# A change to a kernel

A Trainium2 kernel in raw Bass. Each change is traced through the code before it is run; then its result is given, and at the end why.

## The inputs

From the reference program:

~~~python
kernel_name = 'mk_audio_tower_d4_tok_aud1d1024_r4_08eda1'
~~~

The reference program's inputs, by name, type and shape:

~~~text
x: float32 [16, 4000]
L0_tok_W_h: float32 [512, 32]
L0_tok_b_h: float32 [512]
L0_tok_W_o: float32 [256, 512]
L0_tok_b_o: float32 [256]
L0_tok_W_r: float32 [256, 32]
L0_tok_b_r: float32 [256]
L0_attn_gamma: float32 [256]
L0_attn_w_q: float32 [256, 128]
L0_attn_w_kv: float32 [256, 256]
L0_attn_w_out: float32 [128, 256]
L0_ffn_Wg: float32 [256, 8]
L0_ffn_bg: float32 [8]
L0_ffn_W1: float32 [8, 256, 256]
L0_ffn_b1: float32 [8, 256]
L0_ffn_W2: float32 [8, 256, 256]
L0_ffn_b2: float32 [8, 256]
L1_attn_time_maa_x: float32 [1, 1, 256]
L1_attn_time_maa_w: float32 [1, 1, 256]
L1_attn_time_maa_k: float32 [1, 1, 256]
L1_attn_time_maa_v: float32 [1, 1, 256]
L1_attn_time_maa_r: float32 [1, 1, 256]
L1_attn_time_maa_g: float32 [1, 1, 256]
L1_attn_time_maa_w1: float32 [256, 160]
L1_attn_time_maa_w2: float32 [5, 32, 256]
L1_attn_time_decay: float32 [1, 1, 256]
L1_attn_time_decay_w1: float32 [256, 64]
L1_attn_time_decay_w2: float32 [64, 256]
L1_attn_time_faaaa: float32 [16, 16]
L1_attn_W_r: float32 [256, 256]
L1_attn_W_k: float32 [256, 256]
L1_attn_W_v: float32 [256, 256]
L1_attn_W_g: float32 [256, 256]
L1_attn_W_o: float32 [256, 256]
L1_attn_ln_w: float32 [256]
L1_attn_ln_b: float32 [256]
L1_ffn_w_gate: float32 [768, 256]
L1_ffn_w_up: float32 [768, 256]
L1_ffn_w_down: float32 [256, 768]
L2_attn_Wq: float32 [256, 256]
L2_attn_bq: float32 [256]
L2_attn_Wk: float32 [256, 256]
L2_attn_bk: float32 [256]
L2_attn_Wv: float32 [256, 256]
L2_attn_bv: float32 [256]
L2_attn_Wo: float32 [256, 256]
L2_attn_bo: float32 [256]
L2_ffn_gate_w: float32 [16, 256]
L2_ffn_bias_e: float32 [16]
L2_ffn_up_w: float32 [16, 128, 256]
L2_ffn_down_w: float32 [16, 256, 128]
L2_ffn_shared_up: float32 [512, 256]
L2_ffn_shared_down: float32 [256, 512]
L3_attn_Lambda_real: float32 [128]
L3_attn_Lambda_imag: float32 [128]
L3_attn_C_real: float32 [256, 128]
L3_attn_C_imag: float32 [256, 128]
L3_attn_param_D: float32 [256]
L3_attn_ln_gamma: float32 [256]
L3_attn_ln_beta: float32 [256]
L3_ffn_router_w: float32 [8, 256]
L3_ffn_w1: float32 [8, 1024, 256]
L3_ffn_b1: float32 [8, 1024]
L3_ffn_w2: float32 [8, 256, 1024]
L3_ffn_b2: float32 [8, 256]
~~~

## The kernel

This version passes the check below. Parts that the changes do not touch are left out, as marked.

~~~python
from contextlib import ExitStack
import concourse.bass as bass
from concourse import mybir
F32 = mybir.dt.float32
I32 = mybir.dt.int32
BF16 = mybir.dt.bfloat16
ACT = mybir.ActivationFunctionType
ALU = mybir.AluOpType
AX = mybir.AxisListType
ds = bass.ds
SEQS = 16
SEQ = 250
C = 256
P = 128
KC = C // P
TT = 125
NT = SEQS * SEQ // TT
# ... lines 18 to 24 left out
class Steps:
    def __init__(self, eng, sem):
        self.eng, self.sem, self.base, self.k, self.turn, self.per = eng, sem, 0, 0, None, 0
    def then(self, ins):
# ... lines 29 to 31 left out
        self.eng.wait_ge(self.sem, value if self.turn is None else self.turn * self.per + value)
# ... lines 33 to 39 left out
class Core:
    def __init__(self, nc, ctx, dram, out):
        self.nc, self.ctx, self.dram, self.out, self.rows = nc, ctx, dram, out, None
# ... lines 43 to 47 left out
class Layer:
    def __init__(self, core, name):
        self.core, self.nc, self.name, self.stack = core, core.nc, name, ExitStack()
        self.sems = []
    def __enter__(self):
        self.stack.__enter__()
        return self
    def __exit__(self, *a):
        if self.sems and a[0] is None:
            with self.nc.Block() as block:
                @block.gpsimd
                def _(pool):
                    for sem in self.sems:
                        pool.sem_clear(sem)
        return self.stack.__exit__(*a)
    def sb(self, name, shape, dt=F32):
        return self.stack.enter_context(self.nc.sbuf_tensor(f"{self.name}_{name}", shape, dt))
    def ps(self, name, shape, dt=F32):
        return self.stack.enter_context(self.nc.psum_tensor(f"{self.name}_{name}", shape, dt))
    def sem(self, name):
        self.sems.append(self.stack.enter_context(self.nc.semaphore(f"{self.name}_{name}")))
        return self.sems[-1]
    def pool_dma_sem(self, name):
        return self.core.ctx.enter_context(self.nc.semaphore(f"{self.name}_{name}"))
def constants(core):
    nc, ident = core.nc, core.ident
    with Layer(core, "const") as L:
        filled = L.sem("filled")
        with nc.Block() as block:
            @block.gpsimd
            def _(pool):
                nc.gpsimd.memset(ident[:], 0.0).then_inc(filled, 1)
# ... lines 80 to 86 stand in the diff
        moments = L.sb("moments", [TT, 2, UT, 2])
        eps_var = L.sb("eps_var", [TT, 2, UT])
        power = L.sb("power", [TT, UT])
        rstd = L.sb("rstd", [TT, 2, UT])
        xn = L.sb("xn", [TT, 2, UT, C])
        turned = [L.ps(f"turned{s}", [P, KC, BANK]) for s in range(2)]
        steps = L.sem("steps")
        power_set = L.sem("power_set")
        var_ready = L.sem("var_ready")
        rstd_ready = L.sem("rstd_ready")
        xn_ready = L.sem("xn_ready")
        xn_free = L.sem("xn_free")
        out_ready = L.sem("out_ready")
        kept = L.sem("kept")
        rms = rms_gain is not None
        if rows is not None:
            got = L.sb("got", [TT, NT, C])
            arrived = [L.sem(f"arrived{u}") for u in range(NU)]
        with nc.Block() as block:
            @block.sync
            def _(sp):
                if rows is not None:
                    for u in range(NU):
                        sp.dma_start(got[:, u * UT:(u + 1) * UT, :],
                                     rows[u * UNIT:(u + 1) * UNIT, :].rearrange("(t p) c -> p t c", p=TT)).then_inc(arrived[u], 16)
                if beside is not None:
                    beside(sp)
            @block.vector
# ... lines 115 to 120 stand in the diff
                        dve.wait_ge(arrived[u], 16)
                        st.then(nc.vector.tensor_tensor(mine, got[:, u * UT:(u + 1) * UT, :], mine, ALU.add))
                    for t in range(UT):
                        ins = nc.vector.bn_stats(stats[:, s, t, :], h[:, ds(u * UT + t, 1), :])
                    st.then(ins)
                    dve.nop(nofuse=True)
                    for t in range(UT):
                        ins = nc.vector.bn_aggr(moments[:, s, t, :], stats[:, s, t, :])
                    st.then(ins)
                    ins = nc.vector.tensor_scalar(eps_var[:, s, :], moments[:, s, :, 1], LN_EPS, None, ALU.add)
                    if rms:
                        st.then(ins)
                        ins = nc.vector.scalar_tensor_tensor(out=eps_var[:, s, :], in0=eps_var[:, s, :], scalar=1e-24 / C,
                                                             in1=moments[:, s, :, 1], op0=ALU.mult, op1=ALU.max)
                    ins.then_inc(var_ready, 1)
                def normalise(u, s):
                    dve.wait_ge(rstd_ready, u + 1)
                    dve.nop(nofuse=True)
                    dve.wait_ge(xn_free, u + 1)
                    if keep is not None:
                        dve.nop(nofuse=True)
                        dve.wait_ge(kept, u + 1)
                    for t in range(UT):
                        ins = nc.vector.tensor_scalar(xn[:, s, t, :], h[:, ds(u * UT + t, 1), :].rearrange("p a c -> p (a c)"),
                                                      moments[:, s, t, 0:1], rstd[:, s, t:t + 1],
                                                      ALU.subtract, ALU.mult)
                    ins.then_inc(xn_ready, 1)
                measure(0, 0)
                if rows is None:
                    with dve.Fori(0, NU // 2 - 1) as i:
                        st.enter(i, 2 * (2 + (1 if rms else 0)))
                        for s in range(2):
                            measure(i * 2 + s + 1, 1 - s)
                            normalise(i * 2 + s, s)
                        st.leave(NU // 2 - 1)
                else:
                    for u in range(NU - 2):
                        measure(u + 1, (u + 1) % 2)
                        normalise(u, u % 2)
                measure(NU - 1, 1)
                normalise(NU - 2, 0)
# ... lines 162 to 167 stand in the diff
                with pool.Fori(0, NU // 2) as i:
                    for s in range(2):
                        u = i * 2 + s
                        pool.wait_ge(var_ready, u + 1)
                        nc.gpsimd.tensor_tensor(rstd[:, s, :], eps_var[:, s, :], power[:], ALU.pow).then_inc(rstd_ready, 1)
                        if keep is not None:
                            pool.wait_ge(xn_ready, u + 1)
                            nc.gpsimd.tensor_copy(keep[:, ds(u * UT, UT), :], xn[:, s, :, :]).then_inc(kept, 1)
            @block.tensor
            def _(pe):
                pe.sem_inc(xn_free, 2)
                with pe.Fori(0, NU // 2) as i:
                    for s in range(2):
                        u = i * 2 + s
                        pe.wait_ge(xn_ready, u + 1)
                        pe.wait_ge(out_ready, u + 1)
                        for t in range(UT):
                            for k in range(KC):
                                ins = nc.tensor.transpose(turned[s][:, k, t * TT:(t + 1) * TT],
                                                          xn[:, s, t, k * P:(k + 1) * P], ident[0:TT, 0:TT])
                        ins.then_inc(xn_free, 1)
            @block.scalar
            def _(act):
                act.sem_inc(out_ready, 2)
                with act.Fori(0, NU // 2) as i:
                    for s in range(2):
                        u = i * 2 + s
                        act.wait_ge(xn_free, u + 3)
                        for k in range(KC):
                            if rms:
                                ins = nc.scalar.activation(xT[:, k, ds(u * UNIT, UNIT)], turned[s][:, k, 0:UNIT],
                                                           ACT.Copy, scale=rms_gain[:, k:k + 1])
# ... lines 200 to 202 left out
def token_patches(core):
    nc, h, d, ident = core.nc, core.h, core.dram, core.ident
    hid_w, M = d["tok_wh"].shape[1], d["tok_wh"].shape[1] // P
    rows, mrows = d["tok_wr"].shape[0], d["tok_wh"].shape[0]
# ... lines 207 to 210 left out
    with Layer(core, "tok") as L:
        patch = L.sb("patch", [rows, TOK])
# ... lines 213 to 215 left out
        wr = L.sb("wr", [rows, C])
# ... lines 217 to 220 left out
        GROUPS = NB * BLOCK // P // SQUARES
# ... lines 222 to 227 left out
        step, decay, angle, turns, sine, half = (L.sb(n, [P, SEQ]) for n in ("step", "decay", "angle", "turns", "sine", "half"))
# ... lines 229 to 245 left out
        with nc.Block() as block:
# ... lines 247 to 326 left out
            def _(act):
# ... lines 328 to 343 left out
                for u in range(NU):
# ... lines 345 to 352 left out
                    if u == 3:
                        act.wait_ge(args, 1)
                        nc.scalar.activation(decay[:], decay[:], ACT.Exp)
# ... lines 356 to 358 left out
            def _(dve):
# ... lines 360 to 376 left out
                def angles():
# ... lines 378 to 380 left out
                    V.tensor_scalar(decay[:], step[:], a, -1.0, ALU.mult, ALU.mult)
# ... lines 382 to 388 left out
                def terms():
# ... lines 390 to 392 left out
                    V.tensor_tensor(half[:], half[:], decay[:], ALU.mult)
                    st.then(V.tensor_tensor(sine[:], sine[:], decay[:], ALU.mult))
# ... lines 395 to 434 left out
def route(core, name, xT, v, wg, bg, pick, beside=None):
    nc, ident = core.nc, core.ident
    E = v.shape[2]
    with Layer(core, name) as L:
# ... lines 439 to 441 left out
        before = L.sb("before", [TT, E, E])
# ... lines 443 to 453 left out
        n_loads = 1 + (bg is not None) + pick.loads
        with nc.Block() as block:
            @block.sync
            def _(sp):
                sp.dma_start(wg_sb[:], wg).then_inc(loaded, 16)
                if bg is not None:
                    sp.dma_start(bg_sb[:], bg).then_inc(loaded, 16)
                pick.load(sp, work, loaded)
                if beside is not None:
                    beside.on_sp(sp)
            @block.gpsimd
            def _(pool):
# ... lines 466 to 469 left out
                if beside is not None:
                    beside.on_pool(pool)
            @block.tensor
            def _(pe):
# ... lines 474 to 488 left out
                if beside is not None:
                    beside.on_pe(pe)
            @block.scalar
            def _(act):
                act.wait_ge(loaded, 16 * n_loads)
                for u in range(NU):
# ... lines 495 to 497 left out
                    if bg is not None:
# ... lines 499 to 505 left out
                if beside is not None:
                    beside.on_act(act)
# ... lines 508 to 526 left out
class PickTop1:
# ... lines 528 to 532 left out
    def load(self, sp, w, loaded):
# ... lines 534 to 537 left out
def experts(core, name, xT, sel, n_experts, tiles, w1, w2):
    nc, h = core.nc, core.h
    slots = 2
    with Layer(core, name) as L:
# ... lines 542 to 560 left out
        with nc.Block() as block:
            @block.sync
            def _(sp):
                def load(e, s, turn):
                    for dst, src in ((w1_sb[s], w1), (w2_sb[s], w2)):
                        sp.dma_start(dst[:].rearrange("p a b -> p (a b)"), src[ds(e, 1)].rearrange("a p n -> p (a n)")).then_inc(w_ready[s], 16)
                for s in range(slots):
                    load(s, s, 0)
                with sp.Fori(1, n_experts // slots) as pair:
                    for s in range(slots):
                        sp.wait_ge(hid_used, (pair * slots + s - 1) * (NU * tiles) + 2)
                        load(pair * slots + s, s, pair)
# ... lines 573 to 636 left out
class PickTop2:
# ... lines 638 to 640 left out
    def buffers(self, L, E):
        return dict(gt=L.sb("gt", [TT, NT * E, E]), ge=L.sb("ge", [TT, NT * E, E]), rank=self.ranks or L.sb("rank", [TT, NT, E]),
                    top=L.sb("top", [TT, NT]), fall=L.sb("fall", [TT, NT, E]), grown=L.sb("grown", [TT, NT, E]),
                    keep=L.sb("keep", [TT, NT, E]), total=L.sb("total", [TT, NT]))
    def load(self, sp, w, loaded):
# ... lines 646 to 648 left out
    def run(self, nc, dve, st, v, before, w, asked, answered):
# ... lines 650 to 654 left out
        st.then(nc.vector.tensor_scalar(w["keep"][:], w["rank"][:], 1.5, None, ALU.is_lt))
        dve.wait_ge(answered, 1)
        st.then(nc.vector.tensor_tensor(v[:], w["grown"][:], w["keep"][:], ALU.mult))
# ... lines 658 to 660 left out
class PickGrouped:
    asks_act, on_logits, loads = False, ACT.Sigmoid, 1
    GROUPS, SCALE = 4, 2.5
    def __init__(self, bias):
        self.bias = bias
    def buffers(self, L, E):
        G = self.GROUPS
        return dict(gt=L.sb("gt", [TT, NT * E, E]), ge=L.sb("ge", [TT, NT * E, E]), rank=L.sb("rank", [TT, NT, E]),
                    ggt=L.sb("ggt", [TT, NT * G, G]), gge=L.sb("gge", [TT, NT * G, G]), grank=L.sb("grank", [TT, NT, G]),
                    biased=L.sb("biased", [TT, NT, E]), bias=L.sb("bias", [TT, E]), hi=L.sb("hi", [TT, NT * G, 2]),
                    lo=L.sb("lo", [TT, NT * G, 2]), first=L.sb("first", [TT, NT, G]), second=L.sb("second", [TT, NT, G]),
                    runner=L.sb("runner", [TT, NT, G]), total=L.sb("total", [TT, NT]), gbefore=L.sb("gbefore", [TT, G, G]))
    def load(self, sp, w, loaded):
        sp.dma_start(w["bias"][:], self.bias.broadcast_to([TT, self.bias.shape[1]])).then_inc(loaded, 16)
    def run(self, nc, dve, st, v, before, w, asked, answered):
        E, G = v.shape[2], self.GROUPS
        n = E // G
        biased, hi, lo = w["biased"][:], w["hi"][:], w["lo"][:]
        wide = [TT, NT, E]
        nc.vector.tensor_copy(w["gbefore"][:], before[:, 0:G, 0:G])
        st.then(nc.vector.tensor_tensor(biased, v[:], w["bias"][:].unsqueeze(1).broadcast_to(wide), ALU.add))
        b4 = biased.rearrange("p t (g a b) -> p (t g) a b", g=G, a=2)
# ... lines 683 to 692 left out
        in_group = w["grank"][:].rearrange("p t g -> p (t g)").unsqueeze(2).broadcast_to([TT, NT * G, n])
        b3 = biased.rearrange("p t (g n) -> p (t g) n", g=G)
# ... lines 695 to 704 left out
        self.nc, self.h, self.xT, self.w1, self.w2 = core.nc, core.h, xT, w1, w2
# ... lines 706 to 777 left out
def grouped_experts(core):
    d = core.dram
    E, tiles = d["f2_w1"].shape[0], d["f2_w2"].shape[2] // C
    with Layer(core, "f2") as L:
        xT = L.sb("xT", [P, KC, TOK])
        sel = L.sb("sel", [TT, NT, E])
        layer_norm(core, "f2ln", xT)
        with Layer(core, "f2sh") as LS:
            shared = SharedExpert(core, LS, xT, d["f2_s1"][0], d["f2_s2"][0])
            route(core, "f2rt", xT, sel, d["f2_wg"], None, PickGrouped(d["f2_bias"]), beside=shared)
# ... lines 788 to 800 left out
def routed_layer(core, name, n_picked, pick, w1, b1, w2, b2, wg, bg):
# ... lines 802 to 810 left out
    with Layer(core, name) as L:
# ... lines 812 to 820 left out
        with Layer(core, name + "p") as LP:
            xT = LP.sb("xT", [P, KC, TOK])
            keep = LP.sb("keep", [TT, NT, C])
# ... lines 824 to 839 left out
            layer_norm(core, name + "ln", xT, keep=keep, beside=start_loads)
            store = StoreRows([(x_rows.rearrange("(t p) c -> p t c", p=TT), keep[:])], rows_stored)
            route(core, name + "rt", xT, sel, wg, bg, pick(ranks), beside=store)
# ... lines 843 to 848 left out
        core.rows = None if adding else y_rows
# ... lines 850 to 854 left out
        before = L.sb("before", [TT, TT])
# ... lines 856 to 864 left out
        first = L.sb("first", [TT, E])
# ... lines 866 to 983 left out
        xT = L.sb("xT", [P, 2, KC, P])
# ... lines 985 to 1136 left out
def softmax_attention(core):
    nc, h, ident, d = core.nc, core.h, core.ident, core.dram
    HEADS, HD, HALF = 16, 16, SEQ // 2
    ROWS, G = 4, 4
    SCORE = float(C) ** -0.5
    with Layer(core, "a2") as L:
        xT = L.sb("xT", [P, KC, TOK])
# ... lines 1144 to 1154 left out
        def load(sp):
# ... lines 1156 to 1160 left out
        layer_norm(core, "a2ln", xT, beside=load)
# ... lines 1162 to 1168 left out
        q = L.sb("q", [P, 2, G, SEQ])
        k = L.sb("k", [P, 2, G, SEQ])
        v = L.sb("v", [HALF, 2, 2, HEADS, 2 * HD])
        top = L.sb("top", [HALF, 2, 2, ROWS, 2 * HD])
        probsT = L.sb("probsT", [HALF, 2, ROWS, 2, SEQ])
        o = L.sb("o", [P, G, SEQ])
# ... lines 1175 to 1177 left out
        s_ps = L.ps("s_ps", [P, ROWS, 2, BANK // 2])
# ... lines 1179 to 1190 left out
        def over_turns(eng, turn, st=None, steps_of_turn=0):
            turn(0, 0, first=True)
            with eng.Fori(0, SEQS // 2 - 1) as i:
                if st is not None:
# ... lines 1195 to 1197 left out
                if st is not None:
# ... lines 1199 to 1202 left out
        with nc.Block() as block:
# ... lines 1204 to 1232 left out
            def _(pe):
# ... lines 1234 to 1245 left out
                def score(s, g):
                    for a in range(2):
                        for m in range(ROWS):
                            rows = slice(32 * m, 32 * m + 32)
                            ins = nc.tensor.matmul(s_ps[0:HALF, m, a, 0:SEQ], q[rows, s, g, a * HALF:(a + 1) * HALF],
                                                   k[rows, s, g, :], start=True, stop=True)
# ... lines 1252 to 1258 left out
                def score_transposed(s, g):
                    for a in range(2):
                        for m in range(ROWS):
                            rows = slice(32 * m, 32 * m + 32)
                            ins = nc.tensor.matmul(transposed_scores(m // 2)[:, m % 2, a, 0:SEQ],
                                                   k[rows, s, g, a * HALF:(a + 1) * HALF], q[rows, s, g, :], start=True, stop=True)
                            if a == 1 and m % 2 == 1:
                                ins.then_inc(st_ready, 1)
                def mix(s, g):
                    for a in range(2):
                        for m in range(ROWS):
                            rows = slice(32 * m, 32 * m + 32)
                            ins = nc.tensor.matmul(o_ps[rows, g % 2, 0:SEQ], v[:, s, a, 4 * g + m, :], probsT[:, g % 2, m, a, :],
                                                   start=(a == 0), stop=(a == 1), skip_group_check=True)
                    ins.then_inc(av_done, 1)
                def to_tokens(a):
                    for g in range(G):
# ... lines 1276 to 1496 left out
def taylor_attention(core):
    nc, h, ident, d = core.nc, core.h, core.ident, core.dram
    HEADS, HD, HALF = 8, 16, SEQ // 2
    ROWS = 4
    HC = HEADS * HD
    SCALE, DEN_EPS = float(HD) ** -0.5, 1e-5
    with Layer(core, "a0") as L:
        xT = L.sb("xT", [P, KC, TOK])
# ... lines 1505 to 1515 left out
        def load(sp):
# ... lines 1517 to 1519 left out
        layer_norm(core, "a0ln", xT, rms_gain=gamma, beside=load)
# ... lines 1521 to 1532 left out
        s_ps = [L.ps(f"s_ps{m}", [HALF, 2, BANK // 2]) for m in range(ROWS)]
# ... lines 1534 to 1541 left out
        def over_turns(eng, turn, st=None, steps_of_turn=0):
            turn(0, 0, first=True)
            with eng.Fori(0, SEQS // 2 - 1) as i:
                if st is not None:
# ... lines 1546 to 1548 left out
                if st is not None:
# ... lines 1550 to 1553 left out
        with nc.Block() as block:
# ... lines 1555 to 1566 left out
            def _(pe):
# ... lines 1568 to 1579 left out
                def score(s, e):
                    for kh in range(2):
                        for m in range(ROWS):
                            rows = slice(32 * m, 32 * m + 32)
                            ins = nc.tensor.matmul(s_ps[m][:, kh, 0:SEQ], k[rows, s, e, kh * HALF:(kh + 1) * HALF],
                                                   q[rows, s, :], start=True, stop=True)
                            if kh == 1:
                                ins.then_inc(s_ready, 1)
                def mix(s, e):
                    for kh in range(2):
                        for m in range(ROWS):
                            rows = slice(32 * m, 32 * m + 32)
                            ins = nc.tensor.matmul(o_ps[rows, e, 0:SEQ], v[:, s, kh, head(e, m), :], square[:, head(e, m), kh, :],
# ... lines 1593 to 1617 left out
                def turn(b, s, first=False, last=False):
# ... lines 1619 to 1632 left out
                    pe.wait_ge(square_ready, b * HEADS + ROWS)
# ... lines 1634 to 1655 left out
            def _(act):
                def squares(b, e):
                    for m in range(ROWS):
                        act.wait_ge(s_ready, b * HEADS + ROWS * e + m + 1)
# ... lines 1660 to 1729 left out
def token_norm(core, name, u, gain, shift, load, loaded, n_loaded):
    nc, h = core.nc, core.h
    with Layer(core, name) as L:
# ... lines 1733 to 1744 left out
        with nc.Block() as block:
            @block.sync
            def _(sp):
                load(sp)
# ... lines 1749 to 1789 left out
def long_convolution(core):
    nc, h, d = core.nc, core.h, core.dram
    PAIRS = SEQS // 2
    with Layer(core, "a3") as L:
# ... lines 1794 to 1798 left out
        G = L.sb("G", [TT, 4, SEQ])
# ... lines 1800 to 1803 left out
        def load(sp):
            for dst, name in ((gain, "a3_gain"), (shift, "a3_shift"), (skip, "a3_skip")):
                sp.dma_start(dst[:], d[name].broadcast_to([TT, C])).then_inc(loaded, 16)
            for dst, name in ((F, "a3_F"), (G, "a3_G")):
# ... lines 1808 to 1810 left out
        token_norm(core, "a3ln", u, gain[:], shift[:], load, loaded, 16 * 3)
# ... lines 1812 to 1823 left out
        with nc.Block() as block:
            @block.tensor
            def _(pe):
# ... lines 1827 to 1836 left out
                def inverse(i):
# ... lines 1838 to 1841 left out
                    for s in range(2):
                        for slot in range(4):
                            ins = nc.tensor.matmul(y_ps[:, s, :, :], G[:, slot, s * TT:(s + 1) * TT], Y[:, slot, :, :],
# ... lines 1845 to 1933 left out
def quantised_mlp(core):
    nc, h, d = core.nc, core.h, core.dram
    I = d["f1_gate"].shape[1] * P
    M = I // P
    MH = M // 2
    with Layer(core, "f1") as L:
# ... lines 1940 to 1943 left out
        def load(sp):
# ... lines 1945 to 1972 left out
        with Layer(core, "f1x") as LX:
            xT = LX.sb("xT", [P, KC, TOK])
            layer_norm(core, "f1ln", xT, beside=load)
# ... lines 1976 to 2017 left out
            with Layer(core, "f1s") as LS:
# ... lines 2019 to 2024 left out
                def over_units(eng, turn, st=None, steps_of_turn=0):
                    for s in range(2):
                        turn(0, s, ahead=2)
                    with eng.Fori(1, NU - 1) as u:
                        if st is not None:
# ... lines 2030 to 2032 left out
                        if st is not None:
# ... lines 2034 to 2188 left out
def recurrent_mix(core):
    nc, h, d, ident = core.nc, core.h, core.dram, core.ident
    HN, MIX, TM, TD = 16, 5, 32, 64
    LONG, HALF, ROWS = 256, 128, 4
    SPANS = [2 << n for n in range(7)]
    N, MASKED, TAKES = len(SPANS), 4, 6
    GN_EPS = 1e-5 * 64
    with Layer(core, "m1") as L:
        xT = L.sb("xT", [P, KC, TOK])
        w1 = L.sb("w1", [P, KC, MIX * TM])
        w2a = L.sb("w2a", [P, C])
        w2b = L.sb("w2b", [TM, C])
        mx = L.sb("mx", [P, KC])
        mf = L.sb("mf", [P, MIX, KC])
        tdecay = L.sb("tdecay", [P, KC])
        td1 = L.sb("td1", [P, KC, TD])
        td2 = L.sb("td2", [TD, C])
        bonus = L.sb("bonus", [P, KC])
        wr, wk, wv, wg, wo = (L.sb(n, [P, KC, C]) for n in ("wr", "wk", "wv", "wg", "wo"))
        ln_w = L.sb("ln_w", [P, KC])
        ln_b = L.sb("ln_b", [P, KC])
        same = L.sb("same", [P, P])
        half = L.sb("half", [P, 2])
        inside = L.sb("inside", [P, MASKED, 64], I32)
        mean16 = L.sb("mean16", [P, P])
        loads = [(w1, "m1_w1"), (w2a, "m1_w2a"), (w2b, "m1_w2b"), (mx, "m1_mx"), (mf, "m1_mf"), (tdecay, "m1_tdecay"),
                 (td1, "m1_td1"), (td2, "m1_td2"), (bonus, "m1_bonus"), (wr, "m1_wr"), (wk, "m1_wk"), (wv, "m1_wv"),
                 (wg, "m1_wg"), (wo, "m1_wo"), (ln_w, "m1_lnw"), (ln_b, "m1_lnb"), (same, "m1_same"), (half, "m1_half"),
                 (inside, "m1_inside")]
        all_loaded = 16 * len(loads)
        loaded = L.sem("loaded")
# ... lines 2220 to 2249 stand in the diff
        const, xs_ready, xf_ready, spans_ready, level_ready = (L.sem(n) for n in "const xs_ready xf_ready spans_ready level_ready".split())
        (t5_made, mix_made, td1_made, k_made, td2_made, v_made, r_made, g_made, own_made, near_made, turned, a_made, av_done,
         mean_made, var_made, out_made) = (L.sem(n) for n in
            ("t5_made mix_made td1_made k_made td2_made v_made r_made g_made own_made near_made turned a_made av_done "
             "mean_made var_made out_made").split())
        (t5_ready, tw_ready, k_ready, d_log, d_ready, v_ready, r_ready, g_ready, vt_ready, a_act, sq_ready, std_ready) = (
            L.sem(n) for n in "t5_ready tw_ready k_ready d_log d_ready v_ready r_ready g_ready vt_ready a_act sq_ready std_ready".split())
        (xxx_ready, mixed_ready, prod_ready, a_dve, own_taken, near_taken, y_ready, yc_ready, z_ready, added, steps,
         pool_steps) = (
            L.sem(n) for n in
            "xxx_ready mixed_ready prod_ready a_dve own_taken near_taken y_ready yc_ready z_ready added steps pool_steps".split())
        def blocks(t, span):
            return t.rearrange("p (n two h) -> p n two h", two=2, h=span)
        def pair(t, i):
            return t.rearrange("p c (n two) -> p c n two", two=2)[:, :, :, i]
        def over_turns(turn):
            for b in range(SEQS):
                turn(b, b % 2, last=(b == SEQS - 1))
        def span_products(s, n):
            if n == 0:
                return decay[:].rearrange("p c t -> p (c t)")
            at = sum(KC * LONG >> m for m in range(1, n))
            return spans[:, s, at:at + (KC * LONG >> n)]
        with nc.Block() as block:
            @block.gpsimd
            def _(pool):
# ... lines 2276 to 2294 stand in the diff
                    span = 1 << n
# ... lines 2296 to 2301 stand in the diff
                    early = blocks(ks[:, s, :, :].rearrange("p c t -> p (c t)"), span)[:, :, 0, :]
                    G.tensor_tensor(early, early, over[:, :, 1:2].broadcast_to([P, count, span]), ALU.mult)
                    later = rm[:, s, :, :, :].rearrange("p e c (n two h) -> p e (c n) two h", two=2, h=span)[:, :, :, 1, :]
                    G.tensor_tensor(later, later, over[:, :, 0:1].unsqueeze(1).broadcast_to([P, 2, count, span]),
# ... lines 2306 to 2318 stand in the diff
                            grow(b + 1, 1 - s, 0)
                pool.wait_ge(const, 1)
# ... lines 2321 to 2327 stand in the diff
            @block.tensor
            def _(pe):
                def weights(w):
                    return [[w[:, i, c * P:(c + 1) * P] for i in range(KC)] for c in range(KC)]
                def stream(f):
                    return [xf[:, f, i, :] for i in range(KC)]
                def project(bank, lhs, rhs, done, rows=P):
                    for c in range(len(lhs)):
                        for i in range(len(rhs)):
                            ins = nc.tensor.matmul(bank[0:rows, c, 0:SEQ], lhs[c][i], rhs[i], start=(i == 0), stop=(i == len(rhs) - 1))
                    ins.then_inc(done, 1)
                A, B, C_, D = side[0], side[1], side[2], y_ps
                FRONT = ("t5", "mix01", "mix23", "td1", "k", "mix4", "td2", "r")
                def t5_front(b):
                    pe.wait_ge(xxx_ready, b + 1)
                    if b == 1:
                        pe.nop(nofuse=True)
                        pe.wait_ge(k_ready, 1)
                    if b == 2:
                        pe.nop(nofuse=True)
                        pe.wait_ge(vt_ready, 1)
                    if b > 2:
                        pe.nop(nofuse=True)
                        pe.wait_ge(added, b - 2)
                    for i in range(KC):
                        nc.tensor.matmul(A[:, 0, 0:SEQ], w1[:, i, 0:4 * TM], xxx[:, i, :], start=(i == 0), stop=(i == KC - 1))
                    for i in range(KC):
                        ins = nc.tensor.matmul(A[0:TM, 1, 0:SEQ], w1[:, i, 4 * TM:], xxx[:, i, :], start=(i == 0), stop=(i == KC - 1))
                    ins.then_inc(t5_made, 1)
                def mix_two(b, f):
                    if f == 0:
# ... lines 2359 to 2367 left out
                    else:
                        pe.wait_ge(mixed_ready, b * MIX + 2)
                    for c in range(KC):
                        for bank, m in ((B, f), (C_, f + 1)):
                            rows = slice(TM * m, TM * m + TM)
                            ins = nc.tensor.matmul(bank[:, c, 0:SEQ], w2a[rows, c * P:(c + 1) * P], t5[rows, 0, :], start=True, stop=True,
# ... lines 2374 to 2376 left out
                def mix_last(b):
                    pe.wait_ge(mixed_ready, b * MIX + 3)
                    project(B, [[w2b[:, c * P:(c + 1) * P]] for c in range(KC)], [t5[0:TM, 1, :]], mix_made)
                def td1_front(b):
                    pe.wait_ge(xf_ready, b * MIX + 1)
# ... lines 2382 to 2384 left out
                    project(D, [[td1[:, i, :] for i in range(KC)]], stream(0), td1_made, rows=TD)
# ... lines 2386 to 2388 left out
                def k_front(b):
                    pe.wait_ge(xf_ready, b * MIX + 2)
# ... lines 2391 to 2394 left out
                def r_front(b):
                    pe.wait_ge(xf_ready, b * MIX + 4)
                    pe.nop(nofuse=True)
                    pe.wait_ge(mixed_ready, b * MIX + 5)
# ... lines 2399 to 2404 left out
                def values(b):
                    pe.wait_ge(xf_ready, b * MIX + 3)
# ... lines 2407 to 2412 left out
                def gates(b):
                    pe.wait_ge(xf_ready, b * MIX + 5)
# ... lines 2415 to 2441 left out
                def diagonal(b, last=False):
# ... lines 2443 to 2446 left out
                    else:
                        pe.wait_ge(mixed_ready, (b + 1) * MIX + 4)
                    nc.tensor.matmul(C_[:].rearrange("p c t -> p (c t)"), same[:], ruk[:].rearrange("p c t -> p (c t)"),
                                     start=True, stop=True).then_inc(own_made, 1)
                def neighbours(b):
                    pe.wait_ge(own_taken, b + 1)
                    nc.tensor.matmul(C_[:, 0, :], same[:], rk[:].rearrange("p c t -> p (c t)"),
                                     start=True, stop=True).then_inc(near_made, 1)
# ... lines 2455 to 2464 left out
                def pairs(b, s, n):
                    span = SPANS[n]
                    pe.wait_ge(level_ready, b * N + n + 1)
# ... lines 2468 to 2475 left out
                    if span < HALF:
                        for j in range(2):
                            mine = slice(HALF * j, HALF * j + HALF)
                            for c in range(KC):
                                at = (j * KC + c) * HALF
                                for m in range(ROWS):
                                    rows = slice(32 * m, 32 * m + 32)
                                    right = rm[rows, s, :, c, mine].rearrange("p e (n two h) -> p e n two h", two=2, h=span)[:, :, :, 1, :]
                                    ins = nc.tensor.matmul(a_ps[:, m, at:at + HALF], ks[rows, s, c, mine], right, start=True, stop=True,
                                                           skip_group_check=True)
                    else:
                        for c in range(KC):
                            for m in range(ROWS):
                                rows = slice(32 * m, 32 * m + 32)
                                ins = nc.tensor.matmul(a_ps[:, m, c * LONG:(c + 1) * LONG], ks[rows, s, c, 0:HALF],
                                                       rm[rows, s, :, c, HALF:LONG], start=True, stop=True, skip_group_check=True)
                    ins.then_inc(a_made, 1)
                def mix_near(b, s):
# ... lines 2494 to 2503 left out
                    for j in range(2):
                        for c in range(KC):
                            for e in range(2):
                                for m in range(ROWS):
                                    at = e * 256 + (4 * c + m) * 32
                                    nc.tensor.matmul(y_ps[32 * m:32 * m + 32, c, j * HALF:(j + 1) * HALF], v_tok[:, j, at:at + 32],
                                                     a[:, s, m * 8 + j * 4 + c * 2 + e, :], start=(j + c + e == 0), stop=False,
                                                     skip_group_check=True)
                def mix_far(b):
                    pe.wait_ge(a_act, b * TAKES + TAKES)
                    for c in range(KC):
                        for e in range(2):
                            for m in range(ROWS):
                                at = e * 256 + (4 * c + m) * 32
                                ins = nc.tensor.matmul(y_ps[32 * m:32 * m + 32, c, HALF:LONG], v_tok[:, 0, at:at + 32],
                                                       a_far[:, m, c * LONG + e * HALF:c * LONG + (e + 1) * HALF], start=False,
# ... lines 2520 to 2523 left out
                def turn(b, s, last=False):
                    for n in range(N):
# ... lines 2526 to 2558 left out
            def _(act):
                A = nc.scalar
                def turn_v(b):
                    act.wait_ge(turned, b + 1)
                    for j in range(2):
                        ins = A.copy(v_tok[:, j, :].rearrange("p (e x) -> p e x", e=2)[:, :, 0:256].rearrange("p e (m i) -> p e m i", i=32)[:, :, :, 0:HN],
                                     side[0][:, j, :].rearrange("p (m e i) -> p e m i", e=2, i=HN))
                    ins.then_inc(vt_ready, 1)
                def front(b, s, task):
# ... lines 2568 to 2575 left out
                    elif task == "k":
                        act.wait_ge(k_made, b + 1)
                        A.copy(ks[:, s, :, 0:SEQ], bank[:, :, 0:SEQ]).then_inc(k_ready, 1)
                    elif task == "td2":
                        act.wait_ge(td2_made, b + 1)
                        for c in range(KC):
                            ins = A.activation(decay[:, c, 0:SEQ], bank[:, c, 0:SEQ], ACT.Exp, bias=tdecay[:, c:c + 1])
                        ins.then_inc(d_log, 1)
                        act.wait_ge(d_log, b + 1)
                        A.activation(decay[:, :, 0:SEQ], decay[:, :, 0:SEQ], ACT.Exp, scale=-1.0).then_inc(d_ready, 1)
                    elif task == "r":
                        act.wait_ge(r_made, b + 1)
                        for e in range(2):
                            ins = A.activation(rm[:, s, e, :, 0:SEQ], bank[:, :, 0:SEQ], ACT.Copy, scale=half[:, e:e + 1])
# ... lines 2590 to 2596 left out
                def take_pairs(b, s, n):
                    act.wait_ge(a_made, b * N + n + 1)
                    for m in range(0, ROWS, 2):
# ... lines 2600 to 2613 left out
                def roots(b):
                    act.wait_ge(var_made, b)
                    A.activation(square[:], side[0][:, :, 0:SEQ], ACT.Sqrt, bias=gn_eps[:]).then_inc(std_ready, 1)
                ORDER = (("t5",), ("v", "squares"), ("g", "roots"), ("td1", "k"), ("td2", "vt", "r"), (), ())
                def turn(b, s, last=False):
                    for n in range(N):
# ... lines 2620 to 2628 left out
                                    dict(squares=squares, roots=roots)[task](b)
                            elif not last:
                                front(b + 1, 1 - s, task)
                act.wait_ge(const, 1)
                for task in ("t5", "td1", "k", "td2", "r"):
                    front(0, 0, task)
                over_turns(turn)
                squares(SEQS)
                roots(SEQS)
            @block.vector
            def _(dve):
                st = Steps(dve, steps)
                V = nc.vector
                def shift(b):
                    dve.wait_ge(xs_ready, b + 1)
                    st.then(V.tensor_tensor(xx[:], xs[:, :, 0:SEQ], xs[:, :, 1:SEQ + 1], ALU.subtract))
                    for c in range(KC):
                        ins = V.scalar_tensor_tensor(out=xxx[:, c, :], in0=xx[:, c, :], scalar=mx[:, c:c + 1],
                                                     in1=xs[:, c, 1:SEQ + 1], op0=ALU.mult, op1=ALU.add)
                    ins.then_inc(xxx_ready, 1)
                def scale_x(b, f):
                    dve.wait_ge(mix_made, b * MIX + f + 1)
                    if f >= 2 or b > 0:
                        dve.nop(nofuse=True)
                        dve.wait_ge(xf_ready, b * MIX + f - 1 if f >= 2 else b * MIX)
                    bank = (1, 2, 1, 2, 1)[f]
                    for c in range(KC):
                        ins = V.scalar_tensor_tensor(out=mixed[:, f % 2, c, :], in0=side[bank][:, c, 0:SEQ],
                                                     scalar=mf[:, f, c:c + 1], in1=xx[:, c, :], op0=ALU.add, op1=ALU.mult)
                    ins.then_inc(mixed_ready, 1)
                def begin(b, s):
                    dve.wait_ge(k_ready, b + 1)
                    dve.nop(nofuse=True)
                    dve.wait_ge(r_ready, b + 1)
                    for c in range(KC):
                        V.scalar_tensor_tensor(out=ruk[:, c, 0:SEQ], in0=side[1][:, c, 0:SEQ], scalar=bonus[:, c:c + 1],
                                               in1=ks[:, s, c, 0:SEQ], op0=ALU.mult, op1=ALU.mult)
                    V.tensor_tensor(rk[:, :, 0:SEQ // 2], pair(side[1][:, :, 0:SEQ], 1), pair(ks[:, s, :, 0:SEQ], 0),
                                    ALU.mult).then_inc(prod_ready, 1)
                def take_pairs(b, s, n):
                    dve.wait_ge(a_made, b * N + n + 1)
                    dve.nop(nofuse=True)
                    h = SPANS[n]
                    count = 64 // h
                    keep = inside[:, n, :].rearrange("p (n h) -> p n h", h=h).unsqueeze(1).broadcast_to([P, 16, count, h])
                    for m in range(0, ROWS, 2):
                        out = a[:, s, 8 * m:8 * m + 16, :].rearrange("p q (n two h) -> p q n two h", two=2, h=h)[:, :, :, 1, :]
                        got = a_ps[:, m:m + 2, :].rearrange("p m (q n h) -> p (m q) n h", n=count, h=h)
                        V.copy_predicated(out, keep, got).then_inc(a_dve, 1)
                def diagonal(b, s):
                    dve.wait_ge(v_ready, b + 1)
                    dve.nop(nofuse=True)
                    dve.wait_ge(own_made, b + 1)
                    if b > 0:
                        dve.nop(nofuse=True)
                        dve.wait_ge(y_ready, b)
                    V.tensor_tensor(own[:], side[2][:], v[:, s, :, :], ALU.mult).then_inc(own_taken, 1)
                def neighbours(b, s):
                    dve.wait_ge(near_made, b + 1)
                    V.tensor_tensor(near[:], side[2][:, 0, :].rearrange("p (c n) -> p c n", c=KC), pair(v[:, s, :, :], 0),
                                    ALU.mult).then_inc(near_taken, 1)
                    dve.wait_ge(near_taken, b + 1)
                    dve.nop(nofuse=True)
                    dve.wait_ge(own_taken, b + 1)
                    st.then(V.tensor_tensor(pair(own[:], 1), pair(own[:], 1), near[:], ALU.add))
                def collect(b):
                    dve.wait_ge(av_done, b)
                    V.tensor_tensor(y[:], y_ps[:, :, 0:SEQ], own[:, :, 0:SEQ], ALU.add).then_inc(y_ready, 1)
                def centre(b):
                    dve.wait_ge(mean_made, b)
                    V.tensor_tensor(y[:], y[:], side[0][:, :, 0:SEQ], ALU.subtract).then_inc(yc_ready, 1)
                def inverse(b):
                    dve.wait_ge(std_ready, b)
                    st.then(V.reciprocal(square[:], square[:]))
                def scale(b, s):
                    st.then(V.tensor_tensor(y[:], y[:], square[:], ALU.mult))
                    for c in range(KC):
                        ins = V.tensor_scalar(y[:, c, :], y[:, c, :], ln_w[:, c:c + 1], ln_b[:, c:c + 1], ALU.mult, ALU.add)
                    st.then(ins)
                    dve.nop(nofuse=True)
                    dve.wait_ge(g_ready, b)
                    V.tensor_tensor(y[:], y[:], g[:, s, :, :], ALU.mult).then_inc(z_ready, 1)
                def add(b):
                    dve.wait_ge(out_made, b)
                    mine = h[:, ds(b * 2 - 2, 2), :]
                    V.tensor_tensor(mine, side[0][0:TT, :, :], mine, ALU.add).then_inc(added, 1)
                def turn(b, s, last=False):
                    for n in range(N):
                        if n < MASKED:
                            take_pairs(b, s, n)
                        if n == 0 and b > 0:
                            collect(b)
                        if not last:
                            for f in ((), (0, 1), (2, 3), (4,), (), (), ())[n]:
                                scale_x(b + 1, f)
                        if n == 1 and b > 0:
                            centre(b)
                        if n == 3 and b > 0:
                            inverse(b)
                        if n == 4:
# ... lines 2729 to 2738 stand in the diff
                            add(b)
                dve.wait_ge(const, 1)
                shift(0)
                for f in range(MIX):
                    scale_x(0, f)
                begin(0, 0)
                shift(1)
                over_turns(turn)
                collect(SEQS)
                centre(SEQS)
                inverse(SEQS)
                scale(SEQS, 1)
                add(SEQS)
LAYERS = [token_patches, taylor_attention, top1_experts, recurrent_mix, quantised_mlp, softmax_attention, grouped_experts, long_convolution, top2_experts]
def tower(nc, dram, out):
    with ExitStack() as ctx:
        core = Core(nc, ctx, dram, out)
        constants(core)
        for layer in LAYERS:
            layer(core)
def layouts(a):
    import numpy as np
    def cm(w):
        return w.reshape(-1, P, w.shape[-1]).transpose(1, 0, 2)
    def columns(b):
        return b.reshape(-1, P).T
    def up(w):
        return w.reshape(w.shape[0], KC, P, -1).transpose(0, 2, 1, 3).reshape(w.shape[0], P, -1)
    def down(w):
        return w.reshape(w.shape[0], -1, P, w.shape[2]).transpose(0, 2, 1, 3).reshape(w.shape[0], P, -1)
# ... lines 2769 to 2852 left out
~~~

## The check

Each version is built for the chip and then run in the instruction-level simulator with its race detector on. The run must end, and the outputs must be finite and agree with the reference within bounds. A version can fail by a data race, a semaphore race, a deadlock, NaN or inf, wrong values, a read of memory that it has not written, or a refusal by the build. The simulator fills memory that was never written with NaN and refuses most reads of bytes that still belong to an earlier tile.

## Change 1, to the kernel above

~~~diff
--- before.py
+++ after.py
@@ -80,7 +80,7 @@
                 pool.wait_ge(filled, 1)
                 nc.gpsimd.affine_select(out=ident[:], in_=ident[:], compare_op=ALU.not_equal, fill=1.0,
                                         base=0, pattern=[[-1, P]], channel_multiplier=1)
-def layer_norm(core, name, xT, rms_gain=None, keep=None, beside=None, rows=None):
+def layer_norm(core, name, xT, rms_gain=None, keep=None, beside=None, rows=None, clears=None):
     nc, h, ident = core.nc, core.h, core.ident
     with Layer(core, name) as L:
         stats = L.sb("stats", [TT, 2, UT, 6])
@@ -115,6 +115,8 @@
             def _(dve):
                 st = Steps(dve, steps)
                 nc.vector.memset(power[:], -0.5).then_inc(power_set, 1)
+                if clears is not None:
+                    clears[1]()
                 def measure(u, s):
                     if rows is not None:
                         mine = h[:, u * UT:(u + 1) * UT, :]
@@ -162,6 +164,8 @@
                 normalise(NU - 1, 1)
             @block.gpsimd
             def _(pool):
+                if clears is not None:
+                    clears[0]()
                 pool.wait_ge(power_set, 1)
                 if keep is not None:
                     pool.sem_inc(kept, 2)
@@ -2220,30 +2224,38 @@
         def load(sp):
             for dst, name in loads:
                 sp.dma_start(dst[:], d[name]).then_inc(loaded, 16)
-        layer_norm(core, "m1ln", xT, beside=load, rows=core.rows)
         xs = L.sb("xs", [P, KC, SEQ + 1])
+        decay = L.sb("decay", [P, KC, LONG])
+        v = L.sb("v", [P, 2, KC, LONG])
+        ks = L.sb("ks", [P, 2, KC, LONG])
+        rm = L.sb("rm", [P, 2, 2, KC, LONG])
+        ruk = L.sb("ruk", [P, KC, LONG])
+        rk = L.sb("rk", [P, KC, HALF])
+        v_tok = L.sb("v_tok", [P, 2, 2 * 272])
+        a = L.sb("a", [P, 2, ROWS * 8, HALF])
+        gn_eps = L.sb("gn_eps", [P, 1])
+        def clear_on_pool():
+            for t in (xs, v, ks, rm, ruk, rk, v_tok):
+                nc.gpsimd.memset(t[:], 0.0)
+            nc.gpsimd.memset(a[:, 0, :, :], 0.0)
+            nc.gpsimd.memset(decay[:], 1.0)
+            nc.gpsimd.memset(gn_eps[:], GN_EPS)
+        def clear_on_dve():
+            nc.vector.memset(a[:, 1, :, :], 0.0)
+        layer_norm(core, "m1ln", xT, beside=load, rows=core.rows, clears=(clear_on_pool, clear_on_dve))
         xx = L.sb("xx", [P, KC, SEQ])
         xxx = L.sb("xxx", [P, KC, SEQ])
         t5 = L.sb("t5", [P, 2, SEQ])
         mixed = L.sb("mixed", [P, 2, KC, SEQ])
         xf = L.sb("xf", [P, MIX, KC, SEQ])
         tw = L.sb("tw", [TD, SEQ])
-        decay = L.sb("decay", [P, KC, LONG])
-        v = L.sb("v", [P, 2, KC, LONG])
         g = L.sb("g", [P, 2, KC, SEQ])
-        ks = L.sb("ks", [P, 2, KC, LONG])
-        rm = L.sb("rm", [P, 2, 2, KC, LONG])
         spans = L.sb("spans", [P, 2, KC * LONG])
-        ruk = L.sb("ruk", [P, KC, LONG])
-        rk = L.sb("rk", [P, KC, HALF])
         own = L.sb("own", [P, KC, LONG])
         near = L.sb("near", [P, KC, HALF])
-        v_tok = L.sb("v_tok", [P, 2, 2 * 272])
-        a = L.sb("a", [P, 2, ROWS * 8, HALF])
         a_far = L.sb("a_far", [P, ROWS, BANK])
         y = L.sb("y", [P, KC, SEQ])
         square = L.sb("square", [P, KC, SEQ])
-        gn_eps = L.sb("gn_eps", [P, 1])
         a_ps = L.ps("a_ps", [P, ROWS, BANK])
         y_ps = L.ps("y_ps", [P, KC, LONG])
         side = [L.ps(f"side{s}", [P, KC, LONG]) for s in range(3)]
@@ -2276,19 +2288,14 @@
                 st = Steps(pool, pool_steps)
                 G = nc.gpsimd
                 pool.wait_ge(loaded, all_loaded)
-                for t in (xs, v, ks, rm, ruk, rk, v_tok, a):
-                    G.memset(t[:], 0.0)
-                G.memset(decay[:], 1.0)
-                G.memset(gn_eps[:], GN_EPS)
                 G.tensor_scalar(mean16[:], same[:], 1.0 / HN, None, ALU.mult).then_inc(const, 1)
                 def shift(b):
                     G.tensor_copy(xs[:, :, 1:SEQ + 1], xT[:, :, ds(b * SEQ, SEQ)]).then_inc(xs_ready, 1)
                 def add_x(b, f):
                     pool.wait_ge(mixed_ready, b * MIX + f + 1)
                     G.tensor_tensor(xf[:, f, :, :], mixed[:, f % 2, :, :], xs[:, :, 1:SEQ + 1], ALU.add).then_inc(xf_ready, 1)
-                def multiply_spans(b, s):
-                    pool.wait_ge(d_ready, b + 1)
-                    for n in range(1, N):
+                def multiply_spans(s, first, last):
+                    for n in range(first, last + 1):
                         pair = span_products(s, n - 1).rearrange("p (n two) -> p n two", two=2)
                         st.then(G.tensor_tensor(span_products(s, n), pair[:, :, 0], pair[:, :, 1], ALU.mult))
                 def grow(b, s, n):
@@ -2296,6 +2303,8 @@
                     count = KC * LONG // (2 * span)
                     over = span_products(s, n).rearrange("p (n two) -> p n two", two=2)
                     if n == 0:
+                        pool.wait_ge(d_ready, b + 1)
+                        pool.nop(nofuse=True)
                         pool.wait_ge(prod_ready, b + 1)
                     else:
                         pool.wait_ge(a_made, b * N + n)
@@ -2306,13 +2315,13 @@
                                     ALU.mult).then_inc(level_ready, 1)
                 def turn(b, s, last=False):
                     for n in range(N):
+                        if n < 3:
+                            multiply_spans(s, 2 * n + 1, 2 * n + 2)
                         if n < N - 1:
                             grow(b, s, n + 1)
                         if not last:
                             for f in ((), (), (0, 1), (2, 3), (4,), (), ())[n]:
                                 add_x(b + 1, f)
-                            if n == 4:
-                                multiply_spans(b + 1, 1 - s)
                         if n == 5 and b + 2 < SEQS:
                             shift(b + 2)
                         if n == 6 and not last:
@@ -2321,7 +2330,6 @@
                 shift(0)
                 for f in range(MIX):
                     add_x(0, f)
-                multiply_spans(0, 0)
                 grow(0, 0, 0)
                 shift(1)
                 over_turns(turn)
@@ -2729,10 +2737,10 @@
                             diagonal(b, s)
                             if b > 0:
                                 scale(b, 1 - s)
+                            if not last:
+                                begin(b + 1, 1 - s)
                             neighbours(b, s)
                         if n == 5:
-                            if not last:
-                                begin(b + 1, 1 - s)
                             if b + 2 < SEQS:
                                 shift(b + 2)
                         if n == 6 and b > 0:
~~~

### Trace

1. The hunks in order.
- `layer_norm` gains `clears=None`.
- Its vector block calls `clears[1]()` after the `power` memset.
- Its pool block calls `clears[0]()` before `wait_ge(power_set, 1)`.
- In `recurrent_mix`, `decay, v, ks, rm, ruk, rk, v_tok, a, gn_eps` are allocated before `layer_norm` beside `xs`. `clear_on_pool` clears all of them except `a[:, 1]`, which `clear_on_dve` clears.
- The memsets in front of `const` go.
- `multiply_spans` becomes `(s, first, last)` and loses its `d_ready` wait.
- `grow` at `n == 0` gains `wait_ge(d_ready, b + 1)`.
- The pool `turn` runs two span products at each of n = 0, 1, 2. The calls at n = 4 and in the prologue go.
- The vector `begin(b + 1, 1 - s)` moves from n = 5 to n = 4, between `scale` and `neighbours`.

2. Space. Does the earlier allocation raise the peak? The buffers still allocated after `layer_norm` are `xx` 2000, `xxx` 2000, `t5` 2000, `mixed` 4000, `xf` 10000, `tw` 1000, `g` 4000, `spans` 4096, `own` 2048, `near` 1024, `a_far` 8192, `y` 2000 and `square` 2000, about 44.4 KB. The norm scratch is `got` at 32*256*4 = 32768, plus `xn`. With UT = 4, which fits NT = 32 and `turned` holding UNIT in one bank, `xn` is 8192 and the rest a few hundred bytes: about 41.3 KB. The scratch is freed before the 44.4 KB is taken, so the old peak stays the peak. PSUM allocations do not change.

3. Coverage of the clears. Old list: `xs, v, ks, rm, ruk, rk, v_tok, a` to 0, `decay` to 1, `gn_eps` to GN_EPS. New list: the same, with `a[:, 0]` on pool and `a[:, 1]` on vector. The halves are disjoint and cover both slots. All operands are SBUF, so GpSimd is allowed. `layer_norm` itself touches none of these buffers.

4. Who orders the clears with later readers? The memsets carry no increment. They sit in the norm's `nc.Block()`, and the readers are in the later block. The norm's `xT`, written there by ScalarE, is read by `shift(0)` on pool with no semaphore for it, so the block boundary is already the carrier of such an order. `Layer.__exit__` also inserts another block, which clears semaphores. In the new block `const` still follows `loaded`, and its instruction reads `same`, which that wait covers. No wait on a removed increment remains.

5. Does a clear disturb the norm's counts? Vector clears after `power_set` is incremented, and pool clears before waiting for it. Neither adds an increment. `Steps` counts only `st.then` calls. This closes as delay only.

6. Span products in the first turn. Prologue: `grow(0,0,0)` waits `d_ready` 1 and `prod_ready` 1, and uses `decay` directly. Turn 0, n = 0: products 1 and 2, then `grow(0,0,1)` uses product 1. At n = 1: products 3 and 4, and grow 2. At n = 2: 5 and 6, and grow 3. At n = 3, 4, 5 grows 4, 5, 6 use existing products. Every product precedes its use, and `st.then` waits for each one. A middle turn b = 7 uses slot 1 the same way, after `grow(7,1,0)` at n = 6 of turn 6. The last turn, 15, still makes its own six products, as `multiply_spans` is not under `not last`.

7. `decay` has one slot. Can ScalarE overwrite it with block b+1's values before product 1 of block b has read it? ScalarE writes it in `td2` of b+1, behind `td2_made`. From the front's names, `td2` follows `td1`, whose PE step waits `xf_ready` at (b+1)*MIX + 1. That increment is pool's `add_x(b+1, 0)` at n = 2, after product 1 was waited for at n = 0. The early reader `grow(b, s, 0)` is also finished: `grow(b, s, 1)` waits `a_made` at b*N + 1, which follows PE's `level_ready` wait. The write lands after both reads.

8. Which pool work lost the earlier `d_ready` wait? Only `grow(b, s, 6)` and `shift(b + 2)` lie between the old and new places. `grow` 6 waits `a_made` and does not touch the new `decay`. `shift` rewrites `xs`; its readers are vector's `shift(b+1)` and pool's own adds. `add_x(b+1, 4)` waits `mixed_ready`, which follows `xxx_ready` through PE. That order stands without `d_ready`.

9. The moved `begin`. At n = 4 the vector order is now `diagonal(b)`, `scale(b)`, `begin(b+1)`, `neighbours(b)`. `begin` writes `ruk` and `rk`. For `ruk`, the reader is PE's `diagonal(b)`, whose `own_made` is waited on by vector's `diagonal(b)`. Closed.

10. For `rk`, the reader is PE's `neighbours(b)`: `matmul(C_[:, 0, :], same[:], rk...)` with `near_made`. The old order had vector wait `near_made, b + 1` before `begin` wrote `rk`; the new one does not. What remains is `begin`'s `wait_ge(r_ready, b + 2)`, fed by `r_made` from PE's `r_front(b+1)`. The Trainium skill says on the tensor engine that matmuls start and complete in program order. So if PE issues `neighbours(b)` before `r_front(b+1)`, `r_ready` proves the read done. If it issues it after, `rk` is overwritten under an unordered read. PE's `turn` body and the rest of `r_front` are left out, so this place is not settled by the printed lines.

11. Could the move deadlock? PE's `neighbours(b)` needs `own_taken` b+1, given by `diagonal` ahead of `begin`. `r_front(b+1)` needs `xf_ready` (b+1)*MIX + 4 and `mixed_ready` (b+1)*MIX + 5, from vector's n = 3 and pool's add at n = 3. `k` and `r` on ScalarE come at n = 3 and n = 4. Pool's adds do not wait for `prod_ready` of b+1; only `grow(b+1, 1-s, 0)` at n = 6 does. No printed wait on this path needs vector's `near_taken` of b. Either PE order runs through.

12. `begin` reads `side[1]` after `r_ready`, when ScalarE has finished with that bank. `mix_last(b+1)` had released it by `mixed_ready` +5, which `r_front` waits for. An earlier `prod_ready` only releases the bank sooner, after the reads.

13. Weighing. Clears, spans, `decay` reuse and space close on printed lines. The riskiest new access is the `rk` write in `begin(b+1)` without `near_made`. Its printed cover is `dve.wait_ge(r_ready, b + 1)`, which holds through PE order when `neighbours(b)` precedes `r_front(b+1)`. No printed line shows the opposite order. The forecast is a pass by a modest margin, with a data race on `rk` as the alternative.

Verdict before the run: it passes the check (chance of passing: 57 in 100).

### Result

The version failed with a data race.

~~~text
RaceCondition: Single-core race (core 0)
WRITE(m1_xs) without proper synchronization with prior op READ(m1_xs) which is Pool instruction #166, but this WRITE is only synchronized with Pool instructions through #165.
Prior Instruction I-4268 :  PL TensorTensor wait:S[m1_mixed_ready]>=5 out=[dt.float32@m1_xf_set+2000:[[2500, 128], [1, 500]]] in=[dt.float32@m1_mixed_set:[[1000, 128], [1, 500]], dt.float32@m1_xs_set+1:[[502, 128], [251, 2], [1, 250]]] op=AluOpType.add  update:S[m1_xf_ready]++1
Current Instruction I-4274 :  PL TensorCopy out=[dt.float32@m1_xs_set+1:[[502, 128], [251, 2], [1, 250]]] in=[dt.float32@m1_xT_set+250:[[8000, 128], [4000, 2], [1, 250]]]  update:S[m1_xs_ready]++1
~~~

## Why change 1 failed

Another version passed the same check. Against the failing version:

~~~diff
--- before.py
+++ after.py
@@ -2290,6 +2290,8 @@
                 pool.wait_ge(loaded, all_loaded)
                 G.tensor_scalar(mean16[:], same[:], 1.0 / HN, None, ALU.mult).then_inc(const, 1)
                 def shift(b):
+                    if b > 0:
+                        pool.wait_ge(xf_ready, b * MIX)
                     G.tensor_copy(xs[:, :, 1:SEQ + 1], xT[:, :, ds(b * SEQ, SEQ)]).then_inc(xs_ready, 1)
                 def add_x(b, f):
                     pool.wait_ge(mixed_ready, b * MIX + f + 1)
@@ -2668,6 +2670,9 @@
                     dve.wait_ge(k_ready, b + 1)
                     dve.nop(nofuse=True)
                     dve.wait_ge(r_ready, b + 1)
+                    if b > 0:
+                        dve.nop(nofuse=True)
+                        dve.wait_ge(near_made, b)
                     for c in range(KC):
                         V.scalar_tensor_tensor(out=ruk[:, c, 0:SEQ], in0=side[1][:, c, 0:SEQ], scalar=bonus[:, c:c + 1],
                                                in1=ks[:, s, c, 0:SEQ], op0=ALU.mult, op1=ALU.mult)
~~~

The message names `add_x(0, 4)`: it waits `mixed_ready` >= 5, writes `xf` at element offset 2000 (f = 4) and reads `xs`. Against it stands `shift(1)`, which copies `xT` from column 250 over `xs`.

In the passing kernel, `multiply_spans(0, 0)` ran between the adds and `shift(1)`. Its `st.then` waits made Pool wait for products issued after the fifth add.

The change deletes that call and puts no products before `shift(1)`. `grow(0, 0, 0)` remains. It never waits on its own results, only on `d_ready` and `prod_ready`. The latter comes from `begin`, behind `r_ready`, `r_made` and `pe.wait_ge(xf_ready, b * MIX + 4)`. That proves four adds: Pool instruction #165 and not #166, as the message says.

`pool.wait_ge(xf_ready, b * MIX)` in `shift` cures it: `shift(1)` waits for 5, and `shift(b + 2)` for every add of block b + 1.

The message supplies the rule: a Pool write after a Pool read of the same bytes needs a completed wait or an explicit drain. By the Trainium skill's GPSIMD page, each Q7 core works in order on its own share. Both operands start at partition 0, so one core reads and then rewrites the same partitions. For this pair only the checker objects.

The trace in hindsight. Step 8 went wrong. It lists `xs`'s readers as "vector's `shift(b+1)` and pool's own adds", then checks when the add may start and never whether it has completed before `shift`. Pool's issue order was taken as enough. The prologue, where `multiply_spans(0, 0)` vanished between `add_x(0, 4)` and `shift(1)`, was not examined for this. Step 13 inherits the gap: it names the `rk` write as the riskiest access and the only alternative to a pass, and leaves `xs` out. Step 4's "No wait on a removed increment remains" looked at increments, while the loss was the `st.then` waits.

Following `prod_ready` back to `xf_ready` at `b * MIX + 4` would have shown four adds covered and the fifth not. In the loop, the call removed at n = 4 likewise stood between `add_x(b + 1, 4)` and `shift(b + 2)`. Whether another chain covers that is in lines left out.

Step 10's concern about `rk` was sound but left open. The passing version has no such gap: `dve.wait_ge(near_made, b)` in `begin` restores the order. Whether the failing version would race there was not run.

To carry over. When work with completion waits is moved on a GpSimd queue, list the overwrites that those waits ordered after earlier Pool reads, prologue included, and count on the remaining semaphore chain whether it covers the last read rather than the one before.
